# A change to a kernel

A Trainium2 kernel in raw Bass. Each change is traced through the code before it is run; then its result is given, and at the end why.

## The inputs

From the reference program:

~~~python
kernel_name = 'mk_gps_d1_gnn_r8_b77f11'
~~~

The reference program's inputs, by name, type and shape:

~~~text
x: float32 [1250, 768]
src: int32 [41250]
dst: int32 [41250]
L0_gnn_W1: float32 [768, 2048]
L0_gnn_att_src1: float32 [4, 512]
L0_gnn_att_dst1: float32 [4, 512]
L0_gnn_b1: float32 [2048]
L0_gnn_W2: float32 [2048, 768]
L0_gnn_att_src2: float32 [1, 768]
L0_gnn_att_dst2: float32 [1, 768]
L0_gnn_b2: float32 [768]
L0_mix_qkv_w: float32 [2304, 768]
L0_mix_qkv_b: float32 [2304]
L0_mix_proj_w: float32 [768, 768]
L0_mix_proj_b: float32 [768]
L0_mix_rf: float32 [256, 96]
L0_ffn_Wg: float32 [768, 4]
L0_ffn_bg: float32 [4]
L0_ffn_Wge: float32 [4, 768, 8]
L0_ffn_bge: float32 [4, 8]
L0_ffn_W1: float32 [32, 768, 384]
L0_ffn_b1: float32 [32, 384]
L0_ffn_W2: float32 [32, 384, 768]
L0_ffn_b2: float32 [32, 768]
~~~

## The kernel

This version passes the check below. Parts that the changes do not touch are left out, as marked.

~~~python
from contextlib import ExitStack
import concourse.bass as bass
from concourse import mybir
F32 = mybir.dt.float32
F16 = mybir.dt.float16
BF16 = mybir.dt.bfloat16
I32 = mybir.dt.int32
ALU = mybir.AluOpType
ACT = mybir.ActivationFunctionType
AX = mybir.AxisListType
N = 1250
NT = 10
P = N // NT
D = 768
KD = D // 128
H1 = 4
C1 = 512
F1 = H1 * C1
KF = F1 // 128
# ... lines 20 to 24 left out
RB = 5
EROWS = 324
# ... lines 27 to 31 left out
SLO = 314
# ... lines 33 to 35 left out
MD = D // MH
# ... lines 37 to 39 left out
EPG = NE // NG
NB = 4
FM = 384
KM = FM // 128
SLOT = 128
MAXT = (4 * N + NE * (SLOT - 1)) // SLOT + NE // 4
AHEAD = 3
MAX_AT = 5
XR = 3
NTAB = MAXT + AHEAD + 1
SLOPE = 0.2
# ... lines 51 to 53 left out
    def __init__(self, eng, sem):
        self.eng, self.sem, self.base, self.i, self.per, self.j = eng, sem, 0, 0, 0, 0
# ... lines 56 to 67 left out
    def __init__(self, cx, wide, rest):
        square = lambda a: a.rearrange("p (t d) -> p t d", d=P)
        self.rows = [wide[:, 0:2 * N].rearrange("p (r n) -> p r n", n=N)]
        self.cnt = [square(wide[0:P, (2 + b) * N:(3 + b) * N]) for b in range(2)]
        self.u = square(wide[0:P, 4 * N:5 * N])
        self.e = [square(rest[0:P, b * N:(b + 1) * N]) for b in range(2)]
        self.wt = [square(rest[0:P, (2 + b) * N:(3 + b) * N]) for b in range(2)]
        self.e_ready, self.exp_done, self.w_ready = (cx.sem("gat1_" + s) for s in ("e_ready", "exp_done", "w_ready"))
        self.rows_loaded = [cx.sem(f"gat1_rows_loaded{b}") for b in range(2)]
        self.c_loaded = [cx.sem(f"gat1_c_loaded{b}") for b in range(2)]
class Ctx:
    def __init__(self, nc):
        self.nc, self.sems = nc, []
    def sem(self, name):
        self.sems.append(self.nc.alloc_semaphore(name=name))
        return self.sems[-1]
    def release(self, sems):
        self.nc.clear_and_free_semaphores(sems)
        self.sems = [s for s in self.sems if s not in sems]
    def clear(self):
        self.nc.clear_and_free_semaphores(self.sems)
        self.sems = []
        with self.nc.Block(no_gpsimd_drain=True):
# ... lines 91 to 94 left out
def sb(nc, st, name, shape, dt=F32):
    return st.enter_context(nc.sbuf_tensor(name, shape, dt))
def pb(nc, st, name, shape, dt=F32):
    return st.enter_context(nc.psum_tensor(name, shape, dt))
# ... lines 99 to 128 left out
    blank, loaded, iotas, key_ready, turned, span_ready, copied = (
        cx.sem("edge_" + s) for s in
        ("blank", "loaded", "iotas", "key_ready", "turned", "span_ready", "copied"))
    dve_step = cx.sem("norm_dve_step")
# ... lines 133 to 161 left out
        T = [pb(nc, st, f"edge_T{j}", [128, EROWS]) for j in range(2)]
        block = st.enter_context(nc.Block(no_gpsimd_drain=True))
# ... lines 164 to 315 left out
def proj_phase(nc, cx, block, bank, num, num_used, wa2_step, summed, projected, attn, w, w_loaded, proj_b, gnn_b2, x, xr, x_loaded, x1_dram, ident, W2, a_src2, a_dst2, wa2, stores):
    (loaded, turned, copied_a, copied_d, biased) = (
        cx.sem("proj_" + s) for s in ("loaded", "turned", "copied_a", "copied_d", "biased"))
    a2_loaded = cx.sem("proj_a2_loaded")
    SUMS = 2 * MH
    KC = 4
    w2_loaded = [cx.sem(f"proj_w2_loaded{c}") for c in range(KF // KC)]
# ... lines 323 to 426 left out
def load_mix_weights(sp, half, c, wqkvT, qkv_b, w, brow, w_loaded, b_loaded):
    HW = D // 2
# ... lines 429 to 431 left out
def mix_phase(nc, cx, st, block, bank, rfT, rf_loaded, xnT, ident, w, brow, w_loaded, b_loaded, attn, gnn_w1, a_src, a_dst,
              wa, keyT, sloT, span_tiles, counting, ct_dram, load_second, load_proj, num, num_used, s_stored):
    HH = MH // 2
    HW = HH * MD
    A, HT = MD + 1, NT // 2
# ... lines 437 to 442 left out
     phi, exped, kv_step, kv_copied, consts, kv_opened) = (
# ... lines 444 to 451 left out
    dve_step = cx.sem(tag + "dve_step")
    a_loaded, wa_step = cx.sem(tag + "a_loaded"), cx.sem(tag + "wa_step")
    KH = KD // 2
# ... lines 455 to 477 left out
    S = bank[5][:, 0:SLO]
# ... lines 479 to 483 left out
        second = eng.value_load(spans[0:1, win:win + 1], min_val=RB, max_val=EROWS - RB)
# ... lines 485 to 514 left out
        step = Chain(dve, dve_step)
# ... lines 516 to 647 left out
    def _(pe):
# ... lines 649 to 702 left out
        def open_sums(half):
# ... lines 704 to 706 left out
            for j in range(2):
                pe.matmul(KVf[j], zero[:], vs[:].rearrange("p h a -> p (h a)"), start=True, stop=False,
                          skip_group_check=True).then_inc(kv_opened, 1)
        def numerators(half):
            pe.wait_ge(s_evac, PER * NT * (half + 1))
            with pe.Fori(0, HH // 2) as i:
# ... lines 713 to 720 left out
                for b in range(2):
                    pe.wait_ge(q_exped, i * 12 + (FEATS * half + 6 * b + 12))
                    for j in range(2):
                        pe.wait_ge(num_used, i * 4 + (SUMS * half + 2 * b + j + 1))
                        for t in range(HT):
                            tt = j * HT + t
                            for m in range(2):
                                last = pe.matmul(R[j][:, t, :], phiq[b][:, m, tt * P:(tt + 1) * P],
                                                 kv[:, bass.ds(i * 2 + b, 1), m, :], start=(m == 0), stop=(m == 1),
                                                 skip_group_check=True)
                        last.then_inc(num, 1)
        with pe.register(tag + "count_turn_pe") as count:
            pe.reg_mov(count, 1)
            for half in range(2):
# ... lines 735 to 741 left out
                for t in range(NT):
# ... lines 743 to 754 left out
                    if more:
                        gemm(2, g + 1, t + 1, v_done, v_evac)
# ... lines 757 to 763 stand in the diff
    MASK0, MAX_PER, MAX_PAIR, MT_PAIR = 1, 3, 16, 17
    J = 2 * H1
    turn_pair = lambda t: MASK0 + 4 * t // MAX_PER
# ... lines 767 to 784 stand in the diff
        w = [rest[:, 0:KD * C1].rearrange("p (k n) -> p k n", n=C1), sb(nc, st, "gnn_w1_1", [128, KD, C1])[:]]
        S1, S2, S4 = (sb(nc, st, f"first_S{i}", [128, HK, TOK]) for i in (1, 2, 4))
        WT = [[rest[:, KD * C1 + i * HK * HC:KD * C1 + (i + 1) * HK * HC].rearrange("p (k n) -> p k n", n=HC)
# ... lines 788 to 798 left out
        T = bank[0:3]
        X = [bank[j][0:P, :] for j in (3, 4)]
        Y2, Y5, Y4 = (bank[j][0:P, :] for j in (5, 6, 7))
        width = [4, 4, 2]
        tiles = lambda bank, j, rows: bank[rows, 0:width[j] * P].rearrange("p (t d) -> p t d", d=P)
        B = lambda hd, i, j: w[hd % 2][:, i * HK:(i + 1) * HK, j * HC:(j + 1) * HC]
# ... lines 805 to 867 left out
        def _(dve):
# ... lines 869 to 874 left out
            def weight_sum(hd, i):
# ... lines 876 to 886 left out
                else:
                    dve.wait_ge(t_ready, 4 * hd + 2)
                    ins = dve.tensor_tensor(W[2], B(hd, 1, 0), W[1], ALU.subtract)
# ... lines 890 to 903 left out
            def some_largest(n, part):
                first = MAX_PER * (n - MASK0)
# ... lines 906 to 930 left out
            def slopes():
                step(dve.scalar_tensor_tensor(gat.u, gat.u, SLOPE, gat.u, ALU.mult, ALU.max))
# ... lines 933 to 935 left out
            def weights(t):
                dve.wait_ge(gat.exp_done, t + 1)
                dve.wait_ge(gat.c_loaded[t], 32)
                dve.tensor_tensor(gat.wt[t], gat.e[t], gat.cnt[t], ALU.mult).then_inc(gat.w_ready, 1)
            for n in range(PAIRS):
                hd, i = n // HT, n % HT
                tile_of(n, c11, p2_done, 0, 0, Y2)
                some_largest(n, 0)
                if n == PAIRS - 1:
                    dve.wait_ge(gat.e_ready, 1)
# ... lines 946 to 952 stand in the diff
                if n == PAIRS - 2:
                    for b in range(2):
                        dve.wait_ge(mask_stores[b], 16 * (NT // 2))
                    dve.wait_ge(al_kept, 1)
# ... lines 957 to 964 stand in the diff
                if i >= 1 and hd + 1 < H1:
                    weight_sum(hd + 1, i - 1)
                if n == MAX_PAIR - 1:
                    dve.wait_ge(maxed, H1 * NT)
# ... lines 969 to 977 left out
        def _(act):
            def keep(n, i, j, use):
# ... lines 980 to 1019 left out
        def _(pe):
            def product(bank, stationary, moving, fresh, done):
                for k in range(HK):
                    last = pe.matmul(bank[:, 0:HC], stationary(k), moving[:, k, :], start=fresh and k == 0,
                                     stop=k == HK - 1, skip_group_check=True)
                last.then_inc(done, 1)
            def first(n):
                hd, t = n // HT, n % HT
                if t == 0:
                    pe.wait_ge(w_loaded[hd % 2], 16 * (hd // 2 + 1))
                if n >= 2:
                    pe.wait_ge(x_kept, 3 * (n - 1))
                product(X[n % 2], lambda k: xnT[:, k, t * P:(t + 1) * P], B(hd, 0, 0), True, x_done)
# ... lines 1033 to 1091 left out
            for n in range(PAIRS):
# ... lines 1093 to 1104 left out
                if n == MAX_PAIR:
                    pe.wait_ge(copied, NT)
                    pe.wait_ge(m_ready, 1)
                    for j in range(3):
# ... lines 1109 to 1120 stand in the diff
    HT16 = 16 * NT // 2
    with ExitStack() as st:
        brow = sb(nc, st, "gat1_brow", [128, F1])
        rows = [gat.rows[0], sb(nc, st, "gat1_rows1", [128, 2, N])[:]]
        rden = [sb(nc, st, f"gat1_rden{b}", [P, 1]) for b in range(2)]
# ... lines 1126 to 1139 stand in the diff
                             ).then_inc(rows_loaded[b], 16)
                sp.dma_start(rows[b][:, 1, :], mT_dram[bass.ds(hd, 1), :].partition_broadcast(128)
                             ).then_inc(rows_loaded[b], 16)
            def body(hd, b, first, last):
# ... lines 1144 to 1147 left out
                for t in range(2 if first else 0, NT):
                    sp.wait_ge(w_ready, hd * NT + (t - 1))
                    rows_dma(sp, cnt[t % 2], c_dram[t, :, :].rearrange("p (t d) -> p t d", d=P), c_loaded[t % 2])
                    if first and t % 2 == 0:
                        load_second_weights(sp, t // 2 - 1, W2, w2, w2_loaded)
                    if last and t in (6, 7):
                        sp.wait_ge(stored[t - 6], (H1 - 1) * HT16 + 16)
                        sp.dma_start(first_pair[:, t - 6, :], h1T_dram[t - 6, :, :]).then_inc(first_loaded, 16)
# ... lines 1156 to 1170 stand in the diff
                    dve.wait_ge(rows_loaded[hb], (hd - hb) * 16 + 32)
                dve.wait_ge(e_ready, g)
                step(dve.tensor_tensor(u, al[:, :, bass.ds(hd, 1)].to_broadcast([P, NT, P]),
                                       rows[hb][0:P, 0:1, t * P:(t + 1) * P].to_broadcast([P, NT, P]), ALU.add))
                step(dve.scalar_tensor_tensor(u, u, SLOPE, u, ALU.mult, ALU.max))
                dve.wait_ge(w_ready, g - 1)
                dve.tensor_tensor(e[b], u, rows[hb][0:P, 1:2, t * P:(t + 1) * P].to_broadcast([P, NT, P]),
                                  ALU.subtract).then_inc(e_ready, 1)
            def weights(hd, t):
                b, g = t % 2, hd * NT + t
                dve.wait_ge(exp_done, g + 1)
                dve.wait_ge(c_loaded[b], hd * (2 * HT16) + 32 * (t // 2 + 1))
                dve.wait_ge(agg, g + 1)
                dve.tensor_tensor(wt[b], e[b], cnt[b], ALU.mult).then_inc(w_ready, 1)
            def normalise(hd, t):
# ... lines 1186 to 1194 stand in the diff
                if not (isinstance(g, int) and g == 0):
                    dve.wait_ge(elu_ready, g)
                dve.tensor_scalar(mn[b][:], o[b][:], 0.0, None, ALU.min).then_inc(mn_ready, 1)
            def elu(hd, t):
                b, g = t % 2, hd * NT + t
                dve.wait_ge(exp_mn, g + 1)
                dve.scalar_tensor_tensor(o[b][:], mn[b][:], -1.0, o[b][:], ALU.add, ALU.max).then_inc(elu_ready, 1)
            def body(hd, hb, first, last):
                for t in range(NT):
                    if t + 2 < NT:
                        scores(hd, t + 2, hb)
                    elif not last:
# ... lines 1207 to 1212 stand in the diff
                    elif not last:
                        weights(hd + 1, t + 2 - NT)
# ... lines 1215 to 1217 left out
        def _(act):
# ... lines 1219 to 1223 left out
            def body(hd, hb, first, last):
                for t in range(NT):
# ... lines 1226 to 1230 left out
                    act.wait_ge(mn_ready, hd * NT + (t + 3))
                    act.activation(mn[b][:], mn[b][:], ACT.Exp).then_inc(exp_mn, 1)
# ... lines 1233 to 1239 stand in the diff
            heads(body)
        @block.tensor
# ... lines 1242 to 1254 stand in the diff
            def turn(hd, t):
                b, g = t % 2, hd * NT + t
                pe.wait_ge(elu_ready, g + 1)
                pe.wait_ge(t_evac, g + 1)
# ... lines 1259 to 1264 stand in the diff
                    if t + 1 < NT:
# ... lines 1266 to 1271 stand in the diff
    KC, HW = 4, D // 2
    for j in range(2):
# ... lines 1274 to 1280 stand in the diff
    W = HW + 2
# ... lines 1282 to 1293 stand in the diff
        cx.sem("gat2m_" + s) for s in
        ("row_loaded", "mask_loaded", "maxed", "m_ready", "m_turned", "m_copied", "m_stored"))
    dve_step = cx.sem("gat2m_step")
    with ExitStack() as st:
        junk = sb(nc, st, "gat2p_junk", [P, N])
        alT, mT = junk[0:2, :], junk[0:1, :]
# ... lines 1300 to 1321 stand in the diff
                for i in range(2):
                    sp.wait_ge(h1_stored[i], 16 * ((H1 - 1) * HT + n + 1))
                    sp.dma_start(pair[n % 2][:, i, :], h1T_dram[2 * n + i, :, :]).then_inc(in_loaded[n % 2], 16)
            def load_mask(t):
                rows_dma(sp, mask[:, t, :], mask_dram[t, :, :], mask_loaded)
            def load_sums(n):
# ... lines 1328 to 1333 stand in the diff
                sp.wait_ge(s4_kept, 16 * (n - 1))
                load_pair(n)
                for t in range(4 * (n - 2), min(4 * (n - 1), NT)):
                    load_mask(t)
            sp.wait_ge(x_done, 3 * (HT - 1))
            sp.wait_ge(s4_kept, 16 * (HT - 1))
# ... lines 1340 to 1351 left out
            sp.wait_ge(maxed, NT)
            rows_dma(sp, cnt0, c_dram[0, :, :].rearrange("p (t d) -> p t d", d=P), c_loaded)
        @block.gpsimd
        def _(pool):
            for n in range(HT):
                pool.wait_ge(s1_ready, n + 1)
                pool.dma_start(s_dram[n, :, 0:PART], S).then_inc(s1_kept, 16)
                pool.wait_ge(s4_ready, n + 1)
                pool.dma_start(s_dram[n, :, PART:2 * PART], A(n, 0, 1)).then_inc(s4_kept, 16)
        @block.vector
        def _(dve):
            step = Chain(dve, dve_step)
            def row_sums(n):
                dve.wait_ge(in_loaded[n % 2], 32 * (n // 2 + 1))
                if n >= 1:
                    dve.wait_ge(x_done, 3 * n - 1)
                    dve.wait_ge(s4_ready, n)
                dve.tensor_tensor(S, A(n, 1, 0), A(n, 1, 1), ALU.add).then_inc(s1_ready, 1)
                dve.wait_ge(s1_ready, n + 1)
                dve.tensor_tensor(A(n, 1, 0), A(n, 0, 0), A(n, 1, 0), ALU.subtract).then_inc(s3_ready, 1)
            def row_sums_kept(n):
                dve.wait_ge(s1_kept, 16 * (n + 1))
                dve.tensor_tensor(S, S, A(n, 0, 0), ALU.subtract).then_inc(s2_ready, 1)
            def last_sum(n):
                dve.wait_ge(s2_ready, n + 1)
                dve.wait_ge(p2_done, n + 1)
                dve.tensor_tensor(A(n, 0, 1), A(n, 0, 1), S, ALU.subtract).then_inc(s4_ready, 1)
            def tile_of(n, add, done, i, j, bank, old, kept_before):
                dve.wait_ge(done, n + 1)
                if kept_before:
                    dve.wait_ge(x_kept, 3 * n + kept_before)
                dve.tensor_tensor(C(n, i, j), bank[:, 0:W], old, ALU.add).then_inc(add, 1)
            def largest(t):
                if t >= 1:
# ... lines 1386 to 1400 stand in the diff
                last_sum(n)
                if n + 1 < HT:
                    row_sums(n + 1)
# ... lines 1404 to 1451 left out
            dve.wait_ge(c12, HT)
            dve.wait_ge(c22, HT)
            dve.memset(h2[:, :, 2 * W - 2:2 * W - 1], 1.0)
        @block.scalar
        def _(act):
# ... lines 1457 to 1462 stand in the diff
                keep(n, 3, 1, 1)
            act.wait_ge(copied, 3)
            act.dma_start(al2T_dram, alT).then_inc(stored, 16)
            act.wait_ge(stored, 16)
            act.dma_start(row[:], al2T_dram[0, :].partition_broadcast(128)).then_inc(row_loaded, 16)
            act.dma_start(rows_t[:], al2T_dram[1, :].partition_broadcast(128)).then_inc(rows_loaded, 16)
# ... lines 1469 to 1475 left out
        def _(pe):
            def product(bank, stationary, moving, fresh, done):
                for k in range(KH):
                    last = pe.matmul(bank[:, 0:W], stationary[:, k * P:(k + 1) * P], moving[:, k, :],
                                     start=fresh and k == 0, stop=k == KH - 1, skip_group_check=True)
                last.then_inc(done, 1)
            def first(n):
                pe.wait_ge(in_loaded[n % 2], 32 * (n // 2 + 1))
                if n >= 2:
                    pe.wait_ge(x_kept, 3 * (n - 1))
                product(X[n % 2], A(n, 0, 0), B(0, 0), True, x_done)
            def second(n):
                if n >= 1:
                    pe.wait_ge(c11, n)
                product(Y2, A(n, 0, 1), B(1, 0), True, p2_done)
            def sixth(n):
                if n == 0:
                    pe.wait_ge(t_ready, 2)
                pe.wait_ge(s2_ready, n + 1)
                pe.wait_ge(x_kept, 3 * n + 1)
                product(X[n % 2], S, T2, False, x_done)
            def seventh(n):
                if n == 0:
                    pe.wait_ge(t_ready, 3)
                pe.wait_ge(s3_ready, n + 1)
                pe.wait_ge(x_kept, 3 * n + 2)
                product(X[n % 2], A(n, 1, 0), B(0, 1), False, x_done)
            def fourth(n):
                if n == 0:
                    pe.wait_ge(t_ready, 4)
                else:
# ... lines 1507 to 1512 stand in the diff
                else:
                    pe.wait_ge(c12, n - 1)
                product(X[n % 2], kept(n)[:, 0:PART], T1, True, p5_done)
# ... lines 1516 to 1525 stand in the diff
                seventh(n)
            fifth(0)
            pe.wait_ge(c21, HT)
            pe.wait_ge(c11, HT)
# ... lines 1530 to 1534 left out
            for n in range(HT):
                third(n)
                if n == HT - 3:
                    pe.wait_ge(copied, 3)
                    pe.wait_ge(m_ready, 1)
                    for j in range(3):
                        for t in range(width[j]):
                            last = pe.transpose(T[j][0:1, t, :], m[:, 4 * j + t:4 * j + t + 1], ident[0:P, 0:P])
# ... lines 1543 to 1548 stand in the diff
    def put(self, ins):
        self.n += 1
        ins.then_inc(self.sem, 1)
        return self.n
    def after(self, n):
# ... lines 1554 to 1560 stand in the diff
    L = NG + NE
    TG = NT * NG
    CW = [384, 385]
    CONSTS = 10
    agg, summed, dve_step = (cx.sem("gat2_" + s) for s in ("agg", "summed", "dve_step"))
    (stats_done, sqrt_done, scale_ready, xn_ready, turned, t_evac, w_loaded, lg_done, lg_added, zeroed, zstored) = (
        cx.sem("rn_" + s) for s in
        ("stats_done", "sqrt_done", "scale_ready", "xn_ready", "turned", "t_evac", "w_loaded", "lg_done", "lg_added",
         "zeroed", "zstored"))
    xn_stored = [cx.sem(f"rn_stored{b}") for b in range(2)]
    (consts, exp_in, exp_out, cum_ready, counted, comb_ready, y_done, y_added, pre, cmp_zero) = (
        cx.sem("rt_" + s) for s in
# ... lines 1573 to 1578 stand in the diff
        cnt = [cnt0, sb(nc, st, "gat2_cnt1", [P, NT, P])[:]]
        rden = [sb(nc, st, f"gat2_rden{b}", [P, 1]) for b in range(2)]
# ... lines 1581 to 1607 left out
        rest = sb(nc, st, "rt_rest", [P, TG, EPG])
# ... lines 1609 to 1618 left out
        Z = [[pb(nc, st, f"gat2_Z{b}{j}", [P, CW[j]]) for j in range(2)] for b in range(2)]
        TL = [pb(nc, st, f"rn_T{j}", [128, 512]) for j in range(2)]
        T = [t[:, 0:3 * P].rearrange("p (k d) -> p k d", d=P) for t in TL]
# ... lines 1622 to 1625 left out
        block = st.enter_context(nc.Block(no_gpsimd_drain=True))
# ... lines 1627 to 1693 left out
            def step(ins):
                steps.after(steps.put(ins))
# ... lines 1696 to 1705 left out
            def weights(t):
                b = t % 2
                dve.wait_ge(exp_done, t + 1)
                dve.wait_ge(c_loaded[b], 32 * (t // 2 + 1))
                if t >= 2:
                    dve.wait_ge(agg, t - 1)
                dve.tensor_tensor(wt[b], e[b], cnt[b], ALU.mult).then_inc(w_ready, 1)
# ... lines 1713 to 2041 left out
    w1, w2 = weights
# ... lines 2043 to 2056 left out
    w1, w2 = weights
# ... lines 2058 to 2068 left out
        X = sb(nc, st, "ex_X", [SLOT, D])
# ... lines 2070 to 2077 left out
        block = st.enter_context(nc.Block(no_gpsimd_drain=True))
# ... lines 2079 to 2189 left out
            def first(n):
                e = expert_of(act, n)
                act.wait_ge(gemm2, n)
                for m in range(KM):
                    act.wait_ge(gemm1, n * KM + (m + 1))
                    act.activation(hT[:, m, :], PH[m][:], ACT.Gelu, bias=b1T[:, bass.ds(act.snap(e * KM + m), 1)]
                                   ).then_inc(h_gelu, 1)
# ... lines 2197 to 2236 left out
            def first(n, b):
                pe.wait_ge(xT_d, n + 1)
                pe.wait_ge(xT_a, n + 1)
                for m in range(KM):
                    pe.wait_ge(h_gelu, n * KM + (m + 1))
                    for k in range(KD):
                        last = pe.matmul(PH[m][:], w1[b][:, k, m * 128:(m + 1) * 128], xT[:, k, :],
                                         start=(k == 0), stop=(k == KD - 1))
                    last.then_inc(gemm1, 1)
# ... lines 2246 to 2299 left out
def build(nc, ins, out):
    x = ins["x"]
    dram = lambda name, *shape: nc.dram_tensor(name, shape, F32).ap()
    with ExitStack() as st:
        cx = Ctx(nc)
        x1_dram = dram("x1_dram", N, D)
        alT_dram = dram("alT_dram", 2 * H1, N)
        mT_dram = dram("mT_dram", H1, N)
        al2T_dram = dram("al2T_dram", 2, N)
        m2T_dram = dram("m2T_dram", 1, N)
        ct_dram = dram("ct_dram", NW * 128, SLO)
        c_dram = dram("c_dram", NT, P, N)
        mask_dram = nc.dram_tensor("mask_dram", (NT, P, N), BF16).ap()
        h1T_dram = dram("h1T_dram", NT, 128, KF * P)
        s_dram = dram("s_dram", NT // 2, 128, KF * P)
        ident = sb(nc, st, "ident", [128, 128])
        wa2 = sb(nc, st, "gnn_wa2", [128, KF, 2])
        wa = sb(nc, st, "gnn_wa", [128, KD, 2 * H1])
        with ExitStack() as st1:
            st_x = ExitStack()
            st_b = ExitStack()
            xnT = st_x.enter_context(nc.sbuf_tensor("xnT", [128, KD, N], F32, side="right"))
            with ExitStack() as st2:
# ... lines 2323 to 2356 left out
                bank = [pb(nc, st_b, f"bank{j}", [128, 512])[:] for j in range(8)]
# ... lines 2358 to 2363 left out
                x1_stored = [cx.sem(f"proj_stores{b}") for b in range(XR)]
                proj_phase(nc, cx, block, bank, num, num_used, wa2_step, summed, projected, attn, w_proj, proj_loaded,
                           ins["L0_mix_proj_b"], ins["L0_gnn_b2"], x, xr, xr_loaded, x1_dram, ident, ins["L0_gnn_W2"],
                           ins["L0_gnn_att_src2"], ins["L0_gnn_att_dst2"], wa2, x1_stored)
            al = sb(nc, st, "al", [P, NT, 2 * H1])
            h = [sb(nc, st if hd == 0 else st1, f"h_head{hd}", [128, NT, C1 + 1]) for hd in range(H1)]
            h0 = h[0][:].rearrange("p t c -> p (t c)")
# ... lines 2371 to 2388 stand in the diff
        codes = sb(nc, st, "codes", [P, NT, NE, 6], BF16)
        posm = sb(nc, st, "posm", [P, NT, NE])
# ... lines 2391 to 2397 left out
        b2s = h0[:, 2 * KF * P:2 * KF * P + D]
        b1T = sb(nc, st, "ex_b1T", [128, NE * KM])
# ... lines 2400 to 2405 stand in the diff
                 for b in range(EARLY)]
        def load_experts(eng):
            eng.dma_start(b1T[:], ins["L0_ffn_b1"]).then_inc(b1_loaded, 16)
# ... lines 2409 to 2411 left out
        with ExitStack() as st1:
            h2 = sb(nc, st1, "h2", [P, NT, D + 4])
# ... lines 2414 to 2417 left out
            u, e0, wt0, cnt0 = (scratch[0:P, i * N:(i + 1) * N].rearrange("p (t d) -> p t d", d=P) for i in range(1, 5))
            rows_loaded = cx.sem("gat2_rows_loaded")
# ... lines 2420 to 2433 stand in the diff
        expert_phase(nc, cx, ins["L0_ffn_W1"], ins["L0_ffn_W2"], (ex_w1, ex_w2), EARLY, b1T, ex_loaded, b1_loaded,
                     xn2_dram, out, out_stored, x1, comb, cT, b2s, ident, codes, posm, etab, offs, total, ntile,
                     tstart)
def kernel(**inputs):
# ... lines 2438 to 2441 left out
    ins = {k: nc.dram_tensor(f"in_{k}", a.shape, mybir.dt.from_np(a.dtype), kind="ExternalInput").ap()
# ... lines 2443 to 2447 left out
~~~

## The check

Each version is built for the chip and then run in the instruction-level simulator with its race detector on. The run must end, and the outputs must be finite and agree with the reference within bounds. A version can fail by a data race, a semaphore race, a deadlock, NaN or inf, wrong values, a read of memory that it has not written, or a refusal by the build. The simulator fills memory that was never written with NaN and refuses most reads of bytes that still belong to an earlier tile.

## Change 1, to the kernel above

~~~diff
--- before.py
+++ after.py
@@ -757,7 +757,7 @@
                     keys_values(g, not more)
                 numerators(half)
 def first_layer_phase(nc, cx, block, bank, wa2_step, summed, projected, W1, xnT, wa, ident, al, alT_dram, ct_dram, c_dram, mask_dram, mT_dram, h,
-                      space, gat, x1_stored):
+                      space, gat, x1_stored, p3_done, m_copied, x_kept, ones_set):
     HC, HK, HT = C1 // 2, KD // 2, NT // 2
     PAIRS = H1 * HT
     TOK = HT * P
@@ -767,18 +767,17 @@
     mask_pair = lambda t: MASK0 + (4 * (t - 2) + 3) // MAX_PER + 1
     rows_done, rows_copied, al_turned, al_stored = (
         cx.sem("first_" + s) for s in ("rows_done", "rows_copied", "al_turned", "al_stored"))
-    s_ready, t_ready, x_done, x_kept, p2_done, p5_done, p4_done, p3_done, c11, c22, c21, c12 = (
+    s_ready, t_ready, x_done, p2_done, p5_done, p4_done, c11, c22, c21, c12 = (
         cx.sem("first_" + s) for s in
-        ("s_ready", "t_ready", "x_done", "x_kept", "p2_done", "p5_done", "p4_done", "p3_done", "c11_added", "c22_added",
+        ("s_ready", "t_ready", "x_done", "p2_done", "p5_done", "p4_done", "c11_added", "c22_added",
          "c21_added", "c12_added"))
-    rows_loaded, looped, masked, maxed, turned, copied, m_ready, m_turned, m_copied, m_stored, consts = (
+    rows_loaded, looped, masked, maxed, turned, copied, m_ready, m_turned, m_stored, consts = (
         cx.sem("mask_" + s) for s in ("rows_loaded", "looped", "masked", "maxed", "turned", "copied", "m_ready",
-                                      "m_turned", "m_copied", "m_stored", "consts"))
+                                      "m_turned", "m_stored", "consts"))
     w_loaded = [cx.sem(f"first_w_loaded{b}") for b in range(2)]
     loads = [cx.sem(f"mask_loaded{b}") for b in range(2)]
     mask_stores = [cx.sem(f"mask_mstored{b}") for b in range(2)]
     c_stores = [cx.sem(f"mask_cstored{b}") for b in range(2)]
-    ones_set = cx.sem("first_ones_set")
     dve_step, al_kept = cx.sem("mask_step"), cx.sem("first_al_kept")
     with ExitStack() as st:
         wide, rest = space
@@ -946,7 +945,7 @@
                     raw_logits(1)
                 tile_of(n, c22, p5_done, 1, 1, Y5)
                 if n == PAIRS - 1:
-                    slopes()
+                    weights(0)
                 dve.wait_ge(c22, n + 1)
                 tile_of(n, c21, p4_done, 1, 0, Y4)
                 some_largest(n, 1)
@@ -957,8 +956,6 @@
                     dve.wait_ge(gat.rows_loaded[0], 32)
                     raw_logits(0)
                     slopes()
-                if n == PAIRS - 1:
-                    weights(0)
                 tile_of(n, c12, p3_done, 0, 1, Y5)
                 if n == PAIRS - 2:
                     scores(0)
@@ -1109,12 +1106,10 @@
                         for t in range(width[j]):
                             last = pe.transpose(T[j][0:H1, t * P:(t + 1) * P], m[:, 4 * j + t, :], ident[0:P, 0:P])
                         last.then_inc(m_turned, 1)
-def gat1_phase(nc, cx, b1, h, al, alT_dram, mT_dram, c_dram, h1T_dram, ident, W2, wa2, w2, w2_loaded, ext_ready,
-               first_pair, first_loaded, gat, stored, done_with):
-    agg, mn_ready, exp_mn, elu_ready, turned, t_evac, dve_step, b_loaded = (
-        cx.sem("gat1_" + s) for s in
-        ("agg", "mn_ready", "exp_mn", "elu_ready", "turned", "t_evac", "dve_step", "b_loaded"))
-    cx.release(done_with)
+def gat1_phase(nc, cx, block, bank, p3_done, m_copied, x_kept, ones_set, second, agg, turned, t_evac, done_with, b1, h, al, alT_dram, mT_dram, c_dram, h1T_dram, ident, W2, wa2, w2, w2_loaded, ext_ready,
+               first_pair, first_loaded, gat, stored):
+    mn_ready, exp_mn, elu_ready, dve_step, b_loaded = (
+        cx.sem("gat1_" + s) for s in ("mn_ready", "exp_mn", "elu_ready", "dve_step", "b_loaded"))
     e_ready, exp_done, w_ready, rows_loaded, c_loaded = gat.e_ready, gat.exp_done, gat.w_ready, gat.rows_loaded, gat.c_loaded
     u, e, wt, cnt = gat.u, gat.e, gat.wt, gat.cnt
     HC = C1 // 2
@@ -1126,14 +1121,15 @@
         o = [sb(nc, st, f"gat1_o{b}", [P, C1]) for b in range(2)]
         mn = [sb(nc, st, f"gat1_mn{b}", [P, C1]) for b in range(2)]
         oT = [sb(nc, st, f"gat1_oT{b}", [128, 4, P]) for b in range(2)]
-        Z = [[pb(nc, st, f"gat1_Z{b}{j}", [P, HC + j]) for j in range(2)] for b in range(2)]
-        T = [pb(nc, st, f"gat1_T{b}", [128, 4, P]) for b in range(2)]
-        block = st.enter_context(nc.Block(no_gpsimd_drain=True))
+        Z = [[bank[2 * b + j][0:P, 0:HC + j] for j in range(2)] for b in range(2)]
+        T = [bank[j][:, 0:4 * P].rearrange("p (f d) -> p f d", d=P) for j in (5, 7)]
+        PAIRS = H1 * NT // 2
         def heads(body):
             for hd in range(H1):
                 body(hd, hd % 2, hd == 0, hd == H1 - 1)
         @block.sync
         def _(sp):
+            sp.wait_ge(p3_done, PAIRS)
             sp.dma_start(brow[:], b1.partition_broadcast(128)).then_inc(b_loaded, 16)
             def load_rows(hd, b):
                 sp.dma_start(rows[b][:, 0, :], alT_dram[bass.ds(hd + H1, 1), :].partition_broadcast(128)
@@ -1156,15 +1152,16 @@
             heads(body)
         @block.gpsimd
         def _(pool):
+            pool.wait_ge(p3_done, PAIRS)
+            cx.release(done_with)
             pool.memset(w2[:, :, D + 2:D + 4], 0.0).then_inc(ext_ready, 1)
             pool.tensor_copy(w2[:, :, D // 2:D // 2 + 2], wa2[:]).then_inc(ext_ready, 1)
         @block.vector
         def _(dve):
             step = Chain(dve, dve_step)
-            dve.sem_inc(mn_ready, 2)
+            step(dve.scalar_tensor_tensor(u, u, SLOPE, u, ALU.mult, ALU.max))
             dve.tensor_tensor(e[1], u, rows[0][0:P, 1:2, P:2 * P].to_broadcast([P, NT, P]), ALU.subtract
                               ).then_inc(e_ready, 1)
-            dve.wait_ge(b_loaded, 16)
             def scores(hd, t, hb):
                 b, g = t % 2, hd * NT + t
                 if t == 0:
@@ -1186,9 +1183,11 @@
                 b, g = t % 2, hd * NT + t
                 dve.wait_ge(agg, g + 3)
                 dve.wait_ge(turned, g + 1)
+                if hd == 0 and t == 0:
+                    dve.wait_ge(b_loaded, 16)
                 step(dve.tensor_scalar(rden[b][:], Z[b][1][:, HC:HC + 1], 1e-16, None, ALU.add))
                 step(dve.reciprocal(rden[b][:], rden[b][:]))
-                dve.scalar_tensor_tensor(o[b][:, 0:HC], Z[b][0][:], rden[b][:],
+                dve.scalar_tensor_tensor(o[b][:, 0:HC], Z[b][0], rden[b][:],
                                          brow[0:P, bass.ds(hd * C1, HC)], ALU.mult, ALU.add)
                 step(dve.scalar_tensor_tensor(o[b][:, HC:C1], Z[b][1][:, 0:HC], rden[b][:],
                                               brow[0:P, bass.ds(hd * C1 + HC, HC)], ALU.mult, ALU.add))
@@ -1207,6 +1206,8 @@
                         scores(hd + 1, t + 2 - NT, 1 - hb)
                     if first and t == 0:
                         weights(0, 1)
+                    if last and t == NT - 1:
+                        second.first_sums(dve)
                     normalise(hd, t)
                     if t + 2 < NT:
                         weights(hd, t + 2)
@@ -1233,7 +1234,7 @@
                     act.wait_ge(turned, hd * NT + (t + 3))
                     if not (first and t < 2):
                         act.wait_ge(stored[b], hd * HT16 + 16 * (t // 2))
-                    act.activation(oT[b][:], T[b][:], ACT.Copy).then_inc(t_evac, 1)
+                    act.activation(oT[b][:], T[b], ACT.Copy).then_inc(t_evac, 1)
                     act.wait_ge(t_evac, hd * NT + (t + 3))
                     act.dma_start(h1T_dram[t, :, :].rearrange("p (f d) -> p f d", d=P)[:, bass.ds(hd * 4, 4), :],
                                   oT[b][:]).then_inc(stored[b], 16)
@@ -1242,13 +1243,14 @@
         def _(pe):
             pe.sem_inc(agg, 2)
             pe.sem_inc(turned, 2)
+            pe.sem_inc(mn_ready, 2)
             def aggregate(hd, t):
                 b, g = t % 2, hd * NT + t
                 pe.wait_ge(w_ready, g + 1)
                 pe.wait_ge(mn_ready, g + 1)
                 for j in range(2):
                     for s in range(NT):
-                        last = pe.matmul(Z[b][j][:], wt[b][:, s, :],
+                        last = pe.matmul(Z[b][j], wt[b][:, s, :],
                                          h[hd][0:P, s, j * HC:(j + 1) * HC + j],
                                          start=(s == 0), stop=(s == NT - 1))
                 last.then_inc(agg, 1)
@@ -1259,6 +1261,9 @@
                 for f in range(4):
                     last = pe.transpose(T[b][:, f, :], o[b][:, f * 128:(f + 1) * 128], ident[0:P, 0:P])
                 last.then_inc(turned, 1)
+            pe.wait_ge(m_copied, 3)
+            pe.wait_ge(x_kept, 3 * PAIRS)
+            pe.wait_ge(ones_set, H1)
             aggregate(0, 0)
             def body(hd, hb, first, last):
                 for t in range(NT):
@@ -1266,6 +1271,8 @@
                         aggregate(hd, t + 1)
                     elif not last:
                         aggregate(hd + 1, 0)
+                    else:
+                        second.first_product(pe)
                     turn(hd, t)
             heads(body)
 def load_second_weights(eng, c, W2, w, w_loaded):
@@ -1274,7 +1281,7 @@
         eng.dma_start(w[:, c * KC:(c + 1) * KC, j * (HW + 2):j * (HW + 2) + HW],
                       W2[c * KC * 128:(c + 1) * KC * 128, j * HW:(j + 1) * HW].rearrange("(k p) n -> p k n", p=128)
                       ).then_inc(w_loaded, 16)
-def gat2_project_phase(nc, cx, w, w_loaded, ext_ready, h1T_dram, s_dram, mask_dram, ident, h2, al2T_dram, m2T_dram,
+def gat2_project_phase(nc, cx, block, bank, second_start, done, turned1, t_evac1, w, w_loaded, ext_ready, h1T_dram, s_dram, mask_dram, ident, h2, al2T_dram, m2T_dram,
                        x1_dram, x1_all, x1, x_loaded, rows_t, rows_loaded, first_pair, first_loaded, scratch, c_dram,
                        rows_m, u, e0, wt0, cnt0, m_loaded, e_ready, exp_done, w_ready, c_loaded, h1_stored):
     KH, HT, HW = KF // 2, NT // 2, D // 2
@@ -1282,12 +1289,13 @@
     PART = KH * P
     in_loaded = [first_loaded, cx.sem("gat2p_in1")]
     s_loaded = [cx.sem(f"gat2p_s{k}") for k in range(4)]
-    s1_ready, s2_ready, s3_ready, s4_ready, s1_kept, s4_kept, t_ready, sum_step = (
+    s2_ready, s4_ready, s1_kept, s4_kept, t1_kept = (
+        cx.sem("gat2p_" + s) for s in ("s2_ready", "s4_ready", "s1_kept", "s4_kept", "t1_kept"))
+    x_done, t_ready, s1_ready, s3_ready = (second_start.x_done, second_start.t_ready, second_start.s1_ready,
+                                           second_start.s3_ready)
+    x_kept, p2_done, p4_done, p5_done, p3_done, c11, c21, c22, c12 = (
         cx.sem("gat2p_" + s) for s in
-        ("s1_ready", "s2_ready", "s3_ready", "s4_ready", "s1_kept", "s4_kept", "t_ready", "sum_step"))
-    x_done, x_kept, p2_done, p4_done, p5_done, p3_done, c11, c21, c22, c12 = (
-        cx.sem("gat2p_" + s) for s in
-        ("x_done", "x_kept", "p2_done", "p4_done", "p5_done", "p3_done", "c11_added", "c21_added", "c22_added",
+        ("x_kept", "p2_done", "p4_done", "p5_done", "p3_done", "c11_added", "c21_added", "c22_added",
          "c12_added"))
     turned, copied, stored = (cx.sem("gat2p_" + s) for s in ("turned", "copied", "stored"))
     row_loaded, mask_loaded, maxed, m_ready, m_turned, m_copied, m_stored = (
@@ -1300,22 +1308,21 @@
         pair = [first_pair, sb(nc, st, "gat2p_hT1", [128, 2, KF * P])]
         T1 = sb(nc, st, "gat2p_W1", [128, KH, W])
         flat = x1_all[:].rearrange("p t d -> p (t d)")
-        T2, T4 = (flat[:, i * KH * W:(i + 1) * KH * W].rearrange("p (k n) -> p k n", n=W) for i in range(2))
+        T4, T2 = (flat[:, i * KH * W:(i + 1) * KH * W].rearrange("p (k n) -> p k n", n=W) for i in range(2))
         S = flat[:, 2 * KH * W:2 * KH * W + PART]
         mask = scratch[:].bitcast(BF16)[0:P].rearrange("p (t n) -> p t n", n=N)
         row = sb(nc, st, "gat2p_row", [128, N])
         big = sb(nc, st, "gat2p_big", [P, NT])
         m = sb(nc, st, "gat2p_m", [P, NT])
-        X = [pb(nc, st, f"gat2p_X{b}", [P, 512]) for b in range(2)]
-        Y2, Y4 = (pb(nc, st, f"gat2p_Y{i}", [P, 512]) for i in (2, 4))
-        T = [pb(nc, st, f"gat2p_T{j}", [2, 4, P]) for j in range(3)]
+        X = [bank[j][0:P, :] for j in (4, 6)]
+        Y2, Y4 = bank[0][0:P, :], bank[1][0:P, :]
+        T = [bank[j][0:2, 0:4 * P].rearrange("r (t d) -> r t d", d=P) for j in (2, 3, 5)]
         width = [4, 4, 2]
         B = lambda i, j: w[:, i * KH:(i + 1) * KH, j * W:(j + 1) * W]
         A = lambda n, i, j: pair[n % 2][:, i, j * PART:(j + 1) * PART]
         kept = lambda n: pair[1 - n % 4 // 2][:, n % 2, :]
         C = lambda n, i, j: h2[:, 2 * n + i, j * W:(j + 1) * W]
         al2 = h2[:, :, HW:W]
-        block = st.enter_context(nc.Block(no_gpsimd_drain=True))
         @block.sync
         def _(sp):
             def load_pair(n):
@@ -1328,6 +1335,8 @@
                 sp.wait_ge(s1_kept, 16 * (n + 1))
                 sp.wait_ge(s4_kept, 16 * (n + 1))
                 sp.dma_start(kept(n), s_dram[n, :, :]).then_inc(s_loaded[n % 4], 16)
+            sp.wait_ge(turned1, H1 * NT + 2)
+            sp.wait_ge(t_evac1, H1 * NT + 2)
             load_pair(1)
             for n in range(2, HT):
                 sp.wait_ge(x_done, 3 * (n - 1))
@@ -1386,15 +1395,12 @@
                     dve.wait_ge(maxed, t)
                 dve.tensor_tensor_reduce(out=junk[:], in0=row[0:P, :], in1=mask[:, t, :], scale=1.0, scalar=-3.0e38,
                                          op0=ALU.subtract, op1=ALU.max, accum_out=big[:, t:t + 1]).then_inc(maxed, 1)
-            dve.wait_ge(ext_ready, 2)
-            dve.wait_ge(w_loaded, 128)
-            dve.tensor_tensor(T1[:], B(0, 1), B(0, 0), ALU.subtract).then_inc(t_ready, 1)
-            row_sums(0)
             dve.wait_ge(t_ready, 1)
-            dve.tensor_tensor(T2, B(1, 1), T1[:], ALU.subtract).then_inc(t_ready, 1)
+            dve.tensor_tensor(T2, B(1, 1), second_start.T1, ALU.subtract).then_inc(t_ready, 1)
             row_sums_kept(0)
             dve.tensor_tensor(B(0, 1), B(1, 1), B(0, 1), ALU.subtract).then_inc(t_ready, 1)
             dve.wait_ge(t_ready, 2)
+            dve.wait_ge(t1_kept, 1)
             dve.tensor_tensor(T4, B(1, 0), T2, ALU.subtract).then_inc(t_ready, 1)
             for n in range(HT):
                 tile_of(n, c11, p2_done, 0, 0, Y2, C(n, 0, 0), 1)
@@ -1457,6 +1463,9 @@
             def keep(n, use, i, j):
                 act.wait_ge(x_done, 3 * n + use)
                 act.activation(C(n, i, j), X[n % 2][:, 0:W], ACT.Copy).then_inc(x_kept, 1)
+            act.wait_ge(t_ready, 1)
+            act.wait_ge(done, H1 * NT + 2)
+            act.activation(T1[:], second_start.T1, ACT.Copy).then_inc(t1_kept, 1)
             for n in range(HT):
                 keep(n, 1, 0, 0)
                 keep(n, 2, 0, 1)
@@ -1507,6 +1516,8 @@
                     pe.wait_ge(c21, n)
                 product(Y4, A(n, 1, 1), T4, True, p4_done)
             def fifth(n):
+                if n == 0:
+                    pe.wait_ge(t1_kept, 1)
                 pe.wait_ge(s_loaded[n % 4], 16 * (n // 4 + 1))
                 if n < 2:
                     pe.wait_ge(x_kept, 3 * (HT - n))
@@ -1516,10 +1527,10 @@
             def third(n):
                 pe.wait_ge(c22, n + 1)
                 product(X[n % 2], kept(n)[:, PART:2 * PART], B(1, 1), False, p3_done)
-            pe.wait_ge(ext_ready, 2)
-            pe.wait_ge(w_loaded, 128)
+            pe.wait_ge(turned1, H1 * NT + 2)
             for n in range(HT):
-                first(n)
+                if n >= 1:
+                    first(n)
                 second(n)
                 sixth(n)
                 fourth(n)
@@ -1543,6 +1554,39 @@
                         last.then_inc(m_turned, 1)
                 if n + 2 < HT:
                     fifth(n + 2)
+class SecondStart:
+    def __init__(self, cx, bank, w, h, first_pair, w_loaded, ext_ready, first_loaded):
+        self.KH, self.W = KF // 2, D // 2 + 2
+        self.PART = self.KH * P
+        flat = [t[:].rearrange("p t c -> p (t c)") for t in h]
+        size = self.KH * self.W
+        at = 2 * size - NT * (C1 + 1)
+        self.w, self.first_pair, self.bank = w, first_pair, bank
+        self.T1 = flat[1][:, 0:size].rearrange("p (k n) -> p k n", n=self.W)
+        self.S = flat[2][:, at:at + self.PART]
+        self.w_loaded, self.ext_ready, self.first_loaded = w_loaded, ext_ready, first_loaded
+        self.x_done, self.t_ready, self.s1_ready, self.s3_ready = (
+            cx.sem("gat2p_" + s) for s in ("x_done", "t_ready", "s1_ready", "s3_ready"))
+    def B(self, i, j):
+        return self.w[:, i * self.KH:(i + 1) * self.KH, j * self.W:(j + 1) * self.W]
+    def A(self, i, j):
+        return self.first_pair[:, i, j * self.PART:(j + 1) * self.PART]
+    def first_sums(self, dve):
+        dve.wait_ge(self.ext_ready, 2)
+        dve.wait_ge(self.w_loaded, 128)
+        dve.tensor_tensor(self.T1, self.B(0, 1), self.B(0, 0), ALU.subtract).then_inc(self.t_ready, 1)
+        dve.wait_ge(self.first_loaded, 32)
+        dve.tensor_tensor(self.S, self.A(1, 0), self.A(1, 1), ALU.add).then_inc(self.s1_ready, 1)
+        dve.wait_ge(self.s1_ready, 1)
+        dve.tensor_tensor(self.A(1, 0), self.A(0, 0), self.A(1, 0), ALU.subtract).then_inc(self.s3_ready, 1)
+    def first_product(self, pe):
+        pe.wait_ge(self.ext_ready, 2)
+        pe.wait_ge(self.w_loaded, 128)
+        pe.wait_ge(self.first_loaded, 32)
+        for k in range(self.KH):
+            last = pe.matmul(self.bank[0:P, 0:self.W], self.A(0, 0)[:, k * P:(k + 1) * P], self.B(0, 0)[:, k, :],
+                             start=k == 0, stop=k == self.KH - 1, skip_group_check=True)
+        last.then_inc(self.x_done, 1)
 class Steps:
     def __init__(self, eng, sem):
         self.eng, self.sem, self.n = eng, sem, 0
@@ -1554,7 +1598,7 @@
         self.eng.wait_ge(self.sem, n)
 def gat2_route_phase(nc, cx, al2, rows_m, u, e0, wt0, cnt0, e_ready, exp_done, w_ready, c_loaded, c_dram, h2, x1, x_loaded, rows_t, rows_loaded, wg, wge, bg, bge, xn2_dram,
                      out, ident, b2s, b2_loaded, b2_dram, comb, cT, codes, posm, etab, offs, total, ntile, tstart,
-                     load_experts, out_stored, spare):
+                     load_experts, out_stored, spare, done_with):
     BATCHES = ((0, 4), (4, 7), (7, 10))
     EARLY = 5
     UNITS = [((0, 1), 0), ((0, 1), 1), ((2, 3), 0), ((2, 3), 1), ((4, 5), 0), ((4, 5), 1), ((6,), 0), ((6,), 1)]
@@ -1573,6 +1617,7 @@
         ("consts", "exp_in", "exp_out", "cum_ready", "counted", "comb_ready", "y_done", "y_added", "pre", "cmp_zero"))
     tiles_ready, ends_ready, turns_ready, tab_pe = (
         cx.sem("rt_" + s) for s in ("tiles_ready", "ends_ready", "turns_ready", "tab_pe"))
+    cx.release(done_with)
     with ExitStack() as st:
         e = [e0, sb(nc, st, "gat2_e1", [P, NT, P])[:]]
         wt = [wt0, sb(nc, st, "gat2_wt1", [P, NT, P])[:]]
@@ -2371,18 +2416,20 @@
             wide, rest = sb(nc, st1, "first_wide", [128, 5 * N]), sb(nc, st1, "first_rest", [128, KD * C1 * 7 // 4])
             gat = FirstWeights(Ctx(nc), wide[:], rest[:])
             first_pair = h0[:, 0:2 * KF * P].rearrange("p (i n) -> p i n", i=2)
+            done_with = list(cx.sems)
+            p3_done, m_copied, x_kept, ones_set = (cx.sem("first_" + n) for n in ("p3_done", "m_copied", "x_kept", "ones_set"))
             first_layer_phase(nc, cx, block, bank, wa2_step, summed, projected, ins["L0_gnn_W1"], xnT, wa, ident, al, alT_dram, ct_dram, c_dram, mask_dram,
-                              mT_dram, h, (wide[:], rest[:]), gat, x1_stored)
-            st_b.close()
-            done_with = list(cx.sems)
+                              mT_dram, h, (wide[:], rest[:]), gat, x1_stored, p3_done, m_copied, x_kept, ones_set)
             st_x.close()
             shared = st.enter_context(nc.sbuf_tensor("w2_and_experts", [128, KF * (D + 4)], F32, side="right"))
             w2 = shared[:].rearrange("p (k n) -> p k n", n=D + 4)
             w2_loaded, ext_ready, first_loaded = (
                 cx.sem("gat2p_" + s) for s in ("w_loaded", "ext_ready", "first_loaded"))
             h1_stored = [cx.sem(f"gat1_stored{b}") for b in range(2)]
-            gat1_phase(nc, cx, ins["L0_gnn_b1"], h, al, alT_dram, mT_dram, c_dram, h1T_dram, ident, ins["L0_gnn_W2"],
-                       wa2, w2, w2_loaded, ext_ready, first_pair, first_loaded, gat, h1_stored, done_with)
+            second = SecondStart(cx, bank[4], w2, h, first_pair, w2_loaded, ext_ready, first_loaded)
+            agg1, turned1, t_evac1 = (cx.sem("gat1_" + n) for n in ("agg", "turned", "t_evac"))
+            gat1_phase(nc, cx, block, bank, p3_done, m_copied, x_kept, ones_set, second, agg1, turned1, t_evac1, done_with, ins["L0_gnn_b1"], h, al, alT_dram, mT_dram, c_dram, h1T_dram, ident, ins["L0_gnn_W2"],
+                       wa2, w2, w2_loaded, ext_ready, first_pair, first_loaded, gat, h1_stored)
         x1_all = sb(nc, st, "x1", [128, NT, D])
         x1 = x1_all[0:P]
         x1_loaded = cx.sem("x1_loaded")
@@ -2400,6 +2447,7 @@
         W1C, W2C, EARLY = KD * FM, KM * D, 2
         ex_loaded = [cx.sem(f"ex_w_loaded{b}") for b in range(NB)]
         b1_loaded, b2_loaded, out_stored = cx.sem("ex_b1_loaded"), cx.sem("b2_loaded"), cx.sem("out_stored")
+        keep = ex_loaded + [x1_loaded, b1_loaded, b2_loaded, out_stored]
         ex_w1 = [shared[:, b * (W1C + W2C):b * (W1C + W2C) + W1C].rearrange("p (k n) -> p k n", n=FM)
                  for b in range(EARLY)]
         ex_w2 = [shared[:, b * (W1C + W2C) + W1C:(b + 1) * (W1C + W2C)].rearrange("p (k n) -> p k n", n=D)
@@ -2420,14 +2468,17 @@
             m_loaded, e_ready, exp_done, w_ready = (
                 cx.sem("gat2_" + s) for s in ("m_loaded", "e_ready", "exp_done", "w_ready"))
             c_loaded = [cx.sem(f"gat2_c_loaded{b}") for b in range(2)]
-            gat2_project_phase(nc, cx, w2, w2_loaded, ext_ready, h1T_dram, s_dram, mask_dram, ident, h2, al2T_dram,
+            keep += c_loaded
+            gat2_project_phase(nc, cx, block, bank, second, agg1, turned1, t_evac1, w2, w2_loaded, ext_ready, h1T_dram, s_dram, mask_dram, ident, h2, al2T_dram,
                                m2T_dram, x1_dram, x1_all, x1, x1_loaded, rows_t, rows_loaded, first_pair, first_loaded,
                                scratch, c_dram, rows_m, u, e0, wt0, cnt0, m_loaded, e_ready, exp_done, w_ready,
                                c_loaded[0], h1_stored)
+            st_b.close()
+            done_with = [q for q in cx.sems if q not in keep + [c_loaded[0], e_ready, exp_done, w_ready, rows_loaded]]
             gat2_route_phase(nc, cx, al2, rows_m, u, e0, wt0, cnt0, e_ready, exp_done, w_ready, c_loaded, c_dram, h2, x1, x1_loaded, rows_t, rows_loaded, ins["L0_ffn_Wg"],
                              ins["L0_ffn_Wge"], ins["L0_ffn_bg"], ins["L0_ffn_bge"], xn2_dram, out, ident, b2s,
                              b2_loaded, ins["L0_ffn_b2"], comb, cT, codes, posm, etab, offs, total, ntile, tstart,
-                             load_experts, out_stored, h0[:, 0:2 * KF * P])
+                             load_experts, out_stored, h0[:, 0:2 * KF * P], done_with)
         for b in range(EARLY, NB):
             ex_w1.append(sb(nc, st, f"ex_w1_{b}", [128, KD, FM])[:])
             ex_w2.append(sb(nc, st, f"ex_w2_{b}", [128, KM, D])[:])
~~~

### Trace

1. Hunks in order.
- `first_layer_phase` takes `p3_done, m_copied, x_kept, ones_set` from outside.
- At n=PAIRS-1, `weights(0)` moves up and `slopes()` leaves for the next phase.
- `gat1_phase` uses the shared `block` and `bank`: Z on banks 0-3, T on banks 5 and 7. The `mn_ready` preset moves to PE, and `cx.release` moves into the Pool stream.
- SP, Pool and PE gain start waits. The last head calls `second.first_sums` and `second.first_product`.
- `gat2_project_phase` uses banks 4 and 6 (X), 0 and 1 (Y2, Y4), and 2, 3, 5 (T). T2 and T4 swap places, and ACT copies T1.
- `SecondStart` places T1 in h[1] and S in h[2].
- The route phase releases a filtered semaphore list after `st_b.close()`.

2. The tail of the first layer. PAIRS=20. At n=19 DVE runs `raw_logits(1)`, the c22 tile and `weights(0)`, then c21 and c12. `weights(0)` needs `exp_done` 1 and `c_loaded[0]` 32. `scores(0)` was issued at n=18, so the exponential's input exists. The place of the ACT exponential is left out. wt[0] is rest[2500:3750], inside the storage of w[0] and the even WT; head 3 uses `w[hd % 2]` = w[1], so its first-layer weights are elsewhere. The odd WT's definition is left out.

3. Is the slope of tile 1 lost? The new gat1 DVE stream begins with `step(dve.scalar_tensor_tensor(u, u, SLOPE, ...))` and then subtracts into e[1], giving `e_ready` 2. The operation count is unchanged, and nothing printed writes `u` in between.

4. PSUM handover. `aggregate(0, 0)` writes banks 0 and 1, formerly mask transposes; PE waits `m_copied` 3. `aggregate(0, 1)` writes banks 2 and 3; bank 3 was X[0], which ACT read, and `x_kept` 60 covers it. DVE may still read c12 from bank 6 and c21 from bank 7. Bank 6 is next written by gat2. Bank 7 is first written by `turn(0, 1)`, which waits `elu_ready` 2, later in the DVE stream. Bank 5 closes the same way.

5. Reads of h during aggregation. ACT parts are covered by `x_kept`, ones columns by `ones_set` 4. DVE parts of h[0] precede `weights(0)`, whose `w_ready` PE waits on. The last c12 tile, n=19, belongs to h[3]; head 3's waits need `w_ready` 31, far later in DVE order.

6. `mn_ready`: PE adds 2 before its waits. Could DVE increments stand in? DVE's first `mn_ready` increment follows `agg` 3, and `agg` 3 follows PE's first aggregate, behind its own preset. ACT's first wait is 3 = 2+1. Only one set of increments can meet it.

7. Gat1 tensors over first-layer tensors without a barrier. `brow` and `rows1` are DMA-filled by SP, which waits `p3_done` 20, PE's last product. The odd weights and the S sums are PE operands consumed by then. `o`, `mn` and `oT` are written after `agg` or `turned`. The w2 area is wider than xnT (12352 against 7500 words); both of its writers, SP and Pool, wait `p3_done`. Mask stores were waited on by DVE at n=18, ahead of the c22 that the last product needs.

8. Clearing semaphores. `done_with` is snapshotted before `first_layer_phase` creates its own, so only earlier names are cleared. Pool clears after `p3_done` 20. Gat2 names may reuse the freed numbers: are their increments behind the clear? Pool increments `ext_ready` after it; `first_sums` and `first_product` both wait `ext_ready` 2. SP waits `turned1` 42, and PE's last turn follows `first_product`. ACT waits `t_ready` 1, which is behind `ext_ready`. Reuse is ordered. SP's old waits in the first layer are left out.

9. The early second layer. KH=8, W=386, size=3088, PART=1000. Offset `at` = 6176-5130 = 1046 in h[2]; from h[1]'s start that is 5130+1046 = 6176 = 2*KH*W, where gat2's S lies if tensors are packed without padding. The allocator's rounding is not shown and the Trainium skill does not say. S ends at 7176 of x1's 7680. Heads 1 and 2 are aggregated before DVE reaches head 3's last tile.

10. `first_product` waits `ext_ready` 2, `w_loaded` 128 (4 chunks x 2 x 16) and `first_loaded` 32. It starts a group in bank 4; `turn` writes bank 7 and `second(0)` bank 0, so the PSUM page's bank-wide bit clearing leaves bank 4's bits alone. `sixth(0)` then accumulates with fresh=False. `x_done` counts 1, 2, 3 as before, because `first(0)` is skipped.

11. T1, T2, T4. Old T1 is flat[0:3088], T4 takes that place and T2 takes [3088:6176]. T2 reads old T1 after `t_ready` 1. T4 waits `t_ready` 2 (T2 ready, old T1 read) and `t1_kept` 1 (ACT's copy done). PE's `fifth(0)` waits `t1_kept`. Order holds, with `t_ready` reaching 4 for `fourth(0)`.

12. Gat2 writes over gat1 tensors. SP's `load_pair(1)` waits `turned1` and `t_evac1` 42, so o, mn, brow and rows1 are finished. ACT's T1 copy waits `agg` 42, and its own last evacuation waited for `turned` 42, so h[3], wt, o and mn are done. What of `oT`? ACT issues the last store from `oT[b][:]` and writes T1 with no wait on `stored`; a DMA's issue is not its completion. By printed sizes oT sits near word 33614 past h[1]. By order of allocation T1 comes after x1 (7680), h2 (7720), scratch, junk and pair1, plus `codes`, `posm`, `b1T` and tensors in left-out lines. Its end may fall short of or reach oT; the total cannot be formed.

13. PSUM in gat2: banks 0 and 1 were read by DVE before `elu_ready` 40, which the last turn needed. Bank 6 was last read at n=19. T on bank 5 comes after many `x_kept` waits on ACT, whose evacuations precede those; banks 2 and 3 were last read by DVE before the same `elu_ready` 40. Slices are [0:P, 0:386] and at most 500 words, within a bank.

14. Route release: block and banks close first. The list excludes `e_ready`, `exp_done`, `w_ready`, `rows_loaded`, both `c_loaded`, `x1_loaded` and the expert loads, so pending loads keep their semaphores.

15. Weighing: no printed line gives a certain fault. The riskiest new access is ACT's T1 write, ordered by `act.wait_ge(done, H1 * NT + 2)` and ACT's own earlier wait for `turned` 42 for everything except the last oT stores; an overlap there would be a data race. The S alignment is second. Most handovers have an explicit closing wait, so the forecast is a pass with a data race as the main alternative.

Verdict before the run: it passes the check (chance of passing: 66 in 100).

### Result

The version read memory that it had not written, or went out of bounds.

~~~text
RuntimeError: Attempt to read data for sbuf tensor x1 (id: 100) accessed memory that's potentially conflicting with
  - mix_w (line 96, 
~~~

## Trying a fix

The message, cut inside its list, refuses a read through x1 of bytes that still belong to an earlier tensor; `mix_w` and line 96, the `sb` allocation line, are its first entry. The change writes S in `first_sums` through h[2], at word 1046, over 128 partitions. `gat2_project_phase` then reads S at n = 0 as `flat[:, 6176:7176]` of x1, in the `s1_kept` store, `row_sums_kept(0)`, `last_sum(0)` and `sixth(0)`. No x1 write precedes them. The two addresses agree only without padding after h[1]'s 5130 words; any padding leaves older words, likely mix_w's on partitions 125 to 127. Step 9 raised only the alignment. A repair must give writer and readers one tensor and one address: using `second_start.S` throughout supplies both. T1 already does so, and T2 and T4 are written through x1 before being read.

~~~diff
--- before.py
+++ after.py
@@ -1310,5 +1310,5 @@
         flat = x1_all[:].rearrange("p t d -> p (t d)")
         T4, T2 = (flat[:, i * KH * W:(i + 1) * KH * W].rearrange("p (k n) -> p k n", n=W) for i in range(2))
-        S = flat[:, 2 * KH * W:2 * KH * W + PART]
+        S = second_start.S
         mask = scratch[:].bitcast(BF16)[0:P].rearrange("p (t n) -> p t n", n=N)
         row = sb(nc, st, "gat2p_row", [128, N])
~~~

Every S write and read now names the same h[2] bytes, whatever the allocator's padding. If x1 starts at h[1], S begins at word 6176 or slightly later, behind T2, and a small padding still ends it inside x1's 7680 words, so later x1 loads keep their order. Remaining risks are S's assumed place against the other new tensors and step 12's unfinished oT store under ACT's T1 copy. A pass is more likely than not. Chance of passing: 72 in 100.

The patched version passed the check.

The run confirms that giving S one tensor, `second_start.S`, is enough; it does not show where the allocator puts x1, and it was not run on a chip. With padding the patch cures a wrong address; with x1 packed on h[1] it only quiets the check. No overlap is lost. "No x1 write precedes them" is false for `sixth(0)`: `dve.tensor_tensor(S, S, A(n, 0, 0), ALU.subtract)` writes S first. The partitions named for `mix_w` are a guess.

## Why change 1 failed

The deciding rule is the stated check's: most reads of bytes that still belong to an earlier tensor are refused, the one reported here among them. Before the change `row_sums(0)` wrote S through x1 ahead of every read, so writer and readers shared one name. The change removed that write. Pool's store behind `s1_ready` 1 was the first n = 0 read before and still is, but now no write through x1 stands in front of it. It comes ahead of `row_sums_kept(0)` and `sixth(0)`, which come behind `s1_kept`.

On a chip the outcome would depend on placement. With packed heads starting where x1 starts, the bytes coincide and the sums are right. If the allocator pads the 20520 bytes per head, or places x1 elsewhere, the old `S` would read wrong words. The printed `mix_w` entry speaks for the second: had the bytes coincided, `first_sums` would have rewritten all of them through h[2].

The trace in hindsight. Step 9 stood on the fault. It computed 1046 and 6176 correctly and noted that this is "where gat2's S lies if tensors are packed without padding", then treated the match as an address question. It did not ask which tensor name the first reader uses.

The printed lines showed it: `row_sums(0)` is removed, while `pool.dma_start(s_dram[n, :, 0:PART], S)` keeps `S`. Old T1 made the contrast plain, because its readers were changed to `second_start.T1`.

Step 10 followed the accumulation of `sixth(0)` in bank 4 but did not ask who first wrote its operand `S`. Step 11 did ask that, for T1, T2 and T4 only. Step 15 ranked S second, as an alignment risk behind a possible data race, so the forecast missed the class. Its "no printed line gives a certain fault" is false: the removed `row_sums(0)` and the kept definition of `S` are both printed.

The oT stores and ACT's T1 copy of step 12 are unchanged in the patched version, whose run reported no race between them; their placement remains unprinted.

To carry over. When a change moves a buffer's first write into an earlier phase under another tensor, list every first-trip reader and check that it uses the tensor under which its bytes were last written; an equal computed address does not satisfy a checker that tracks ownership.
